# A change to a kernel

A Trainium2 kernel in raw Bass. Each change is traced through the code before it is run; then its result is given, and at the end why.

## The inputs

From the reference program:

~~~python
kernel_name = 'mk_seq_postln_d1_jaxref_r4_c45933'
_drawn_inputs = setup_inputs
def setup_inputs(seed: int=0):
    np.random.seed(seed)
    _w = jnp.asarray
    def _L0_attn_setup():
        import jax, jax.numpy as jnp
        import numpy as np
        K_FACTOR = 0.5
        key = jax.random.key(seed)
        k1, k2, k3, k4 = jax.random.split(key, 4)
        B, S, H, I = (1, 512, 1024, 2752)
        x = jax.random.normal(k1, (B, S, H), dtype=jnp.float32)
        w_gate = jax.random.normal(k2, (I, H), dtype=jnp.float32) * 0.02
        w_up = jax.random.normal(k3, (I, H), dtype=jnp.float32) * 0.02
        w_down = jax.random.normal(k4, (H, I), dtype=jnp.float32) * 0.02
        return {'x': x, 'w_gate': w_gate, 'w_up': w_up, 'w_down': w_down}
    _L0_attn_in = _L0_attn_setup()
    def _L0_ffn_setup():
        import jax, jax.numpy as jnp
        import numpy as np
        LORA_SCALING = 1.0 / 2.0
        def _qlora_linear(x, wq, A, B):
            w = jnp.tile(wq, (1, 4))
            base = x @ w.T
            lora = x @ A.T @ B.T
            return base + lora * LORA_SCALING
        key = jax.random.key(seed)
        ks = jax.random.split(key, 10)
        d, h, r = (1024, 2752, 2)
        return {'x': jax.random.normal(ks[0], (16, 1, d), dtype=jnp.float32), 'w1q': jax.random.normal(ks[1], (h, d // 4), dtype=jnp.float32) * 0.02, 'a1': jax.random.normal(ks[2], (r, d), dtype=jnp.float32) * 0.02, 'b1': jax.random.normal(ks[3], (h, r), dtype=jnp.float32) * 0.02, 'w3q': jax.random.normal(ks[4], (h, d // 4), dtype=jnp.float32) * 0.02, 'a3': jax.random.normal(ks[5], (r, d), dtype=jnp.float32) * 0.02, 'b3': jax.random.normal(ks[6], (h, r), dtype=jnp.float32) * 0.02, 'w2q': jax.random.normal(ks[7], (d, h // 4), dtype=jnp.float32) * 0.02, 'a2': jax.random.normal(ks[8], (r, h), dtype=jnp.float32) * 0.02, 'b2': jax.random.normal(ks[9], (d, r), dtype=jnp.float32) * 0.02}
    _L0_ffn_in = _L0_ffn_setup()
    _d = {'L0_attn_x': _L0_attn_in['x'], 'L0_attn_w_gate': _L0_attn_in['w_gate'], 'L0_attn_w_up': _L0_attn_in['w_up'], 'L0_attn_w_down': _L0_attn_in['w_down'], 'L0_ffn_w1q': _L0_ffn_in['w1q'], 'L0_ffn_a1': _L0_ffn_in['a1'], 'L0_ffn_b1': _L0_ffn_in['b1'], 'L0_ffn_w3q': _L0_ffn_in['w3q'], 'L0_ffn_a3': _L0_ffn_in['a3'], 'L0_ffn_b3': _L0_ffn_in['b3'], 'L0_ffn_w2q': _L0_ffn_in['w2q'], 'L0_ffn_a2': _L0_ffn_in['a2'], 'L0_ffn_b2': _L0_ffn_in['b2']}
    _x0 = _d['L0_attn_x']
    _d['L0_attn_x'] = jax.random.normal(jax.random.fold_in(jax.random.key(seed), 1), (2, 1024, 1024), dtype=_x0.dtype)
    del _x0
    return _d
def setup_inputs(seed=0):
    import zlib
    import numpy as np
    out = dict(_drawn_inputs(seed))
    spreads = {}
    factors = {'L0_ffn_a1': 8.0,
     'L0_ffn_b1': 8.0,
     'L0_ffn_a3': 8.0,
     'L0_ffn_b3': 8.0,
     'L0_ffn_a2': 8.0,
     'L0_ffn_b2': 8.0}
    for name, (base, spread) in spreads.items():
        noise = np.random.default_rng([zlib.crc32(name.encode()), seed]).standard_normal(out[name].shape)
        drawn = base * np.exp(spread * noise) if base else spread * noise
        out[name] = jnp.asarray(drawn.astype(out[name].dtype))
    for name, factor in factors.items():
        out[name] = (out[name] * factor).astype(out[name].dtype)
    return out
~~~

## The kernel

This version passes the check below. Parts that the changes do not touch are left out, as marked.

~~~python
from contextlib import ExitStack
import concourse.bass as bass
from concourse import mybir
F32 = mybir.dt.float32
F32R = mybir.dt.float32r
I8 = mybir.dt.int8
I32 = mybir.dt.int32
ALU = mybir.AluOpType
ACT = mybir.ActivationFunctionType
AX = mybir.AxisListType
P = 128
TOK, H, I = 2048, 1024, 2752
TB = 512
NB = TOK // TB
NT = TB // P
KH = H // P
CW = 512
WIDTHS = (CW, CW, CW, CW, 384, 320)
NJ = len(WIDTHS)
FIRST = [sum(WIDTHS[:j]) for j in range(NJ)]
assert sum(WIDTHS) == I
EW = 344
KEEP_FROM = I // 2
NC = -(-I // P)
TAIL = I - (NC - 1) * P
SQ = 32
GROUPS = P // SQ
RING = 5
SETS = [list(range(FIRST[j] // P, -(-(FIRST[j] + WIDTHS[j]) // P))) for j in range(NJ)]
ROUNDS = 6
BIG = 1.0e30
EPS = 1e-5
NG = NJ * KH
# ... lines 34 to 41 stand in the diff
KQ = HQ // P
IQ = I // Q4
CQ = -(-IQ // P)
LASTQ = IQ - (CQ - 1) * P
HALF = P // 2
PAIR = HALF + LASTQ
R = 2
LORA = 0.5
STEPS = (CQ - 1) * Q4 + Q4 // 2
IB = (CQ - 1) * Q4 * P + Q4 // 2 * PAIR
LR = 96
NW2 = 2 * CQ
UP = 32
QUAD = (0, UP, 2 * UP, 3 * UP)
# ... lines 56 to 61 stand in the diff
    return 0 if b == 0 else 2 * NG + (2 * NG + ND) * (b - 1)
def up_at(b):
    return NG if b == 0 else gate_at(b) + NG + ND
def down_at(b):
    return gate_at(b + 1) + (NG if b < NB - 1 else 0)
LAST_D = down_at(NB - 1)
USED2 = LAST_D + ND
def rows_of(c):
    return P if c < CQ - 1 else PAIR
def steps_of(c):
    return Q4 if c < CQ - 1 else Q4 // 2
def number(h, p, bb):
# ... lines 74 to 79 left out
class Steps:
    def __init__(self, eng, sem):
        self.eng, self.sem, self.base, self.n, self.outer = eng, sem, 0, 0, []
    def mark(self, ins):
        ins.then_inc(self.sem, 1)
# ... lines 85 to 88 left out
    def done_apart(self, passed):
        self.done()
        self.eng.sem_inc(passed, 1)
# ... lines 92 to 98 left out
def program(nc, xT, xtok, wg, wu, wd, w13, w2, a13, a2, b1, b3, b2, out):
    x1 = nc.dram_tensor("x1", (NB, P, NT, H), F32, kind="Internal").ap()
    with ExitStack() as ctx:
        def sem(name):
            return ctx.enter_context(nc.semaphore(name))
        room = 212600
        arena = ctx.enter_context(nc.sbuf_tensor("arena", [P, room], I8))
        start = nc.sbuf_base - room if nc.sbuf_base >= room else 0
        at = {"next": start}
        def sb(name, shape, dt, size, offset=None):
            n = size
            for d in shape[1:]:
                n *= d
            o = at["next"] if offset is None else offset
            if offset is None:
                at["next"] = -(-(o + n) // 32) * 32
                assert at["next"] <= start + room, (name, at["next"] - start)
# ... lines 116 to 125 stand in the diff
        xTl = sb("xTl", [P, KH, TB], F32R, 4)
        wh = sb("wh", [P, RING * CW], F32R, 4)
        wl = sb("wl", [P, RING * CW], F32R, 4)
        x_in_place = sb("x_in_place", [P, KH, TB], F32, 4, offset=at["xTl"])
        w_in_place = sb("w_in_place", [P, RING * CW], F32, 4, offset=at["wl"])
        sgn = sb("sgn", [P, NT, I], I8, 1)
        junkd = sb("junkd", [P, I], I8, 1)
        junka = sb("junka", [P, I // 2], I8, 1)
        ident = sb("ident", [P, P], F32, 4)
        y = sb("y", [P, NT, H], F32, 4, offset=at["hTh"] + YC * TB * 4)
        scr = sb("scr", [P, I // 2], F32, 4)
        mags = sb("mags", [P, NT, NJ], F32, 4)
# ... lines 138 to 161 left out
        def put(name, shape, dt):
# ... lines 163 to 167 left out
            return sb(name, shape, dt, 4, offset=o)
# ... lines 169 to 175 left out
        assert over["at"] <= at["hTh"]
        over["at"] = at["xTh"]
        w2l = put("w2l", [P, CQ, H], F32R)
        w2_in_place = sb("w2_in_place", [P, CQ, H], F32, 4, offset=at["w2l"])
        xa = put("xa", [P, 2, H], F32)
        assert over["at"] <= at["wh"]
        over["at"] = at["hTh"]
        xsh = put("xsh", [P, 2, KQ, TB], F32R)
        xsl = put("xsl", [P, 2, KQ, TB], F32R)
        lx = put("lx", [P, 2, TB], F32R)
        acc = put("acc", [P, 2, R, TB], F32)
        assert over["at"] <= at["y"]
        over["at"] = at["hTl"]
        hq0h = put("hq0h", [P, CQ, TB], F32R)
        hq0l = put("hq0l", [P, CQ, TB], F32R)
        hq1h = put("hq1h", [P, CQ, TB], F32R)
        w13l = put("w13l", [P, 2, 2, 512], F32R)
        assert over["at"] <= at["xTh"]
        over["at"] = at["wh"]
        hq1l = put("hq1l", [P, CQ, TB], F32R)
# ... lines 196 to 198 left out
        fold = (sb("fold0", [P, CQ, TB], F32, 4, offset=at["hq0l"]), sb("fold1", [P, CQ, TB], F32, 4, offset=at["hq1l"]))
        w13_in_place = sb("w13_in_place", [P, 2, 2, 512], F32, 4, offset=at["w13l"])
        ya = (sb("ya0", [P, 2, H], F32, 4, offset=at["w13l"]), sb("ya1", [P, 2, H], F32, 4, offset=at["w13h"]))
# ... lines 202 to 206 left out
        sg = put("sg", [P, 2, TB], F32)
        h2 = put("h2", [P, 2, TB], F32)
# ... lines 209 to 212 left out
        t2s = put("t2s", [P, TB], F32R)
        rest = put("rest", [P, TB], F32)
        sel = put("sel", [P, R, LR], F32)
        assert over["at"] <= at["mags"]
        halves = sb("halves", [P, KH // 2, P], F32, 4, offset=at["rest"])
        b2raw = sb("b2raw", [P, H], F32, 4, offset=at["t2s"])
        def down_done(name, h):
            c = (at[name] - at[h]) // (TB * 4)
            assert c <= YC
            return LAST_D + 2 * (NC - c)
# ... lines 223 to 232 left out
        hi_done, lo_done, pe_used = sem("hi_done"), sem("lo_done"), sem("pe_used")
# ... lines 234 to 236 left out
        squares_done, t_hi, t_lo = sem("squares_done"), sem("t_hi"), sem("t_lo")
        t_in = [sem(f"t_in{i}") for i in range(2)]
# ... lines 239 to 254 left out
            sem("qh_done"), sem("ql_done"), sem("e_done"), sem("e_evac"), sem("out_done"))
        y_in = [sem(f"y_in{i}") for i in range(2)]
        passed_dve, passed_pool, passed_pe, passed_sp = (
            sem("passed_dve"), sem("passed_pool"), sem("passed_pe"), sem("passed_sp"))
        exact_s = sem("exact_s")
        consts, dve_s, act_s, pool_s = sem("consts"), sem("dve_s"), sem("act_s"), sem("pool_s")
        block = ctx.enter_context(nc.Block())
        FRONT, BACK = slice(0, NT - 1), slice(NT - 1, NT)
        def ring(n, cols=CW):
            return slice(n % RING * CW, n % RING * CW + cols)
        def in_chunk(j, t):
            o = NT * FIRST[j] + t * width(j)
# ... lines 267 to 272 stand in the diff
                if n >= RING:
                    sp.wait_ge(pe_used, n - RING + 1)
                sp.sem_inc(passed_sp, 1)
                sp.dma_start(w_in_place[:, ring(n, cols)], src).then_inc(raw_in[n % RING], 16)
            def load_gu(w, base, i):
                load(base + i, w[i, :, 0:width(i // KH)], width(i // KH))
            def load_x(b, k):
                if b:
# ... lines 281 to 306 stand in the diff
                    if b and i < KH - 3:
                        load_x(b, i + 3)
# ... lines 309 to 324 stand in the diff
            load_up(0)
            for b in range(1, NB):
# ... lines 327 to 334 stand in the diff
            def load_w2(d):
                rows = rows_of(d // 2)
# ... lines 337 to 343 stand in the diff
                sp.wait_ge(b_zero, 2)
                for i, src in ((0, b1), (1, b3)):
                    r0 = UP * (2 * half + i) + R * g
                    sp.dma_start(braw[r0:r0 + R, :], src).then_inc(b_in, 16)
                r0 = 32 * g + R * half
                sp.dma_start(b2raw[r0:r0 + R, :], b2).then_inc(b_in, 16)
            def load_xa(b, t):
                sp.wait_ge(x1_out, 16 * NT * (b + 1))
                i = NT * b + t
                if i >= 2:
                    sp.sem_inc(passed_sp, 1)
                    sp.wait_ge(x1t_done, i - 1)
                sp.sem_inc(passed_sp, 1)
                sp.dma_start(xa[:, i % 2, :], x1[b, :, t, :]).then_inc(xa_in[i % 2], 16)
            def load_13(h, p):
                n = PAIRS * h + p
# ... lines 360 to 366 stand in the diff
                for w in range(2):
                    sp.sem_inc(passed_sp, 1)
                    sp.dma_start(w13_in_place[:, n % 2, w, :], w13[p, w, :, :]).then_inc(w13_in[n % 2][w], 16)
            def load_y(b):
                if b % 2 == 0:
                    sp.wait_ge(w13_used, PAIRS * (b // 2 + 1))
                    sp.sem_inc(passed_sp, 1)
                    for i in range(2):
                        sp.dma_start(ya[i][:, :, :], x1[b, :, 2 * i:2 * i + 2, :]).then_inc(y_in[0], 16)
                else:
                    if b == 1:
                        sp.wait_ge(x1_out, 16 * NT * NB)
                    else:
                        sp.wait_ge(out_done, 16 * NT * (b - 1))
                    sp.sem_inc(passed_sp, 1)
# ... lines 382 to 402 stand in the diff
            for i in range(2, 2 * NT):
                load_xa(i // NT, i % NT)
            for h in range(2):
                for p in range(2, PAIRS):
                    load_13(h, p)
                    if p == PAIRS - 2:
                        load_y(2 * h + 1)
                if h == 0:
                    load_xa(2, 0)
                    load_xa(2, 1)
                load_y(2 * h)
                if h == 0:
                    for i in range(2, 2 * NT):
                        load_xa(2 + i // NT, i % NT)
                    for p in range(2):
                        load_13(1, p)
            sp.wait_ge(out_done, 16 * NT * NB)
        @block.gpsimd
        def _(pool):
# ... lines 422 to 429 left out
            def less(hi, lo, landed, done):
                nc.gpsimd.tensor_tensor(lo, landed, hi.bitcast(F32), ALU.subtract).then_inc(done, 1)
            def low(n, hi, lo, landed):
                pool.wait_ge(hi_done, n + 1)
                less(hi, lo, landed, lo_done)
            def low_gu(base, i):
                s = ring(base + i, width(i // KH))
                low(base + i, wh[:, s], wl[:, s], w_in_place[:, s])
# ... lines 438 to 440 left out
            def low_d(b, d):
                n = down_at(b) + d
                s = ring(n)
                if D_ORDER[d // 2] < NC - 1:
                    low(n, wh[:, s], wl[:, s], w_in_place[:, s])
                else:
                    pool.wait_ge(lo_done, n)
                    low(n, wh[TAIL:P, s], wh[TAIL:P, s], w_in_place[TAIL:P, s])
# ... lines 449 to 453 left out
            def low_gate(b):
                for i in range(NG):
# ... lines 456 to 460 left out
            def inv_std(n, whole=slice(0, NT)):
# ... lines 462 to 464 left out
            for i in range(NG):
# ... lines 466 to 469 left out
            for b in range(1, NB):
# ... lines 471 to 473 left out
                for i in range(NG):
# ... lines 475 to 477 left out
            for d in range(ND):
                low_d(NB - 1, d)
                if d >= ND - NW2:
                    e = d - (ND - NW2)
                    c, sl, rows = e // 2, slice((e % 2) * 512, (e % 2 + 1) * 512), rows_of(e // 2)
# ... lines 483 to 514 left out
        def _(act):
            st = Steps(act, act_s)
            def high(landed, count, hi, piece):
                act.wait_ge(landed, count)
                nc.scalar.copy(hi, piece).then_inc(hi_done, 1)
            def high_ring(n, cols):
                high(raw_in[n % RING], 16 * (n // RING + 1), wh[:, ring(n, cols)], w_in_place[:, ring(n, cols)])
            def high_gu(base, i):
                high_ring(base + i, width(i // KH))
            def high_d(b, d):
                high_ring(down_at(b) + d, CW)
            def high_x(b, k):
                act.wait_ge(x_raw[k], 16 * b + 16)
                nc.scalar.copy(xTh[:, k, :], x_in_place[:, k, :]).then_inc(x_hi, 1)
            def evac(b, j):
                for t in range(NT):
                    if t < NT - 1:
                        act.wait_ge(g_done, 3 * NJ * b + 3 * j + t + 1)
                    else:
                        act.wait_ge(pe_used, gate_at(b) + KH * (j + 1))
                    if b == 1:
                        act.wait_ge(u_freed, 8 + 4 * j + t + 1)
                    dst = s0[:, in_chunk(j, t)] if b == 0 else v[:, t, cols(j)]
                    nc.scalar.activation(dst, banks[2 * t + j % 2][:, 0:width(j)], ACT.Silu).then_inc(g_freed, 1)
            def gate(b):
                for j in range(NJ):
                    for i in range(KH):
                        if j == 0:
                            high_x(b, i)
# ... lines 544 to 551 stand in the diff
                    for t in (2, 3):
                        for h in range(2):
                            st.done()
                            ins = nc.scalar.activation(junka[:, :], v[:, t, h * (I // 2):(h + 1) * (I // 2)], ACT.Sign,
                                                       bias=negt[:, t:t + 1], accum_out=ssum[:, t - 2, h:h + 1])
                            st.mark(ins)
                            if t == 2 or h == 0:
                                piece()
                    st.done()
# ... lines 561 to 576 stand in the diff
                act.wait_ge(nb_ready, b + 1)
                for t in range(NT):
                    norm_tile(t, y[:, t, :])
                for t in range(NT):
                    send_tile(b, t, y[:, t, :], x1[b, :, t, :], x1_out)
            def norm_tile(t, whole):
                nc.scalar.activation(whole, whole, ACT.Identity, scale=rstd[:, t:t + 1],
                                     bias=nbias[:, t:t + 1]).then_inc(norm_done, 1)
            def send_tile(n, t, whole, dst, sent):
                act.wait_ge(norm_done, NT * n + t + 1)
                act.dma_start(dst, whole).then_inc(sent, 16)
            def norm_x1(b, t):
# ... lines 589 to 593 left out
            def copy_u(j):
                for t in range(NT):
                    if t < NT - 1:
                        act.wait_ge(u_done, 3 * j + t + 1)
                    else:
                        act.wait_ge(pe_used, up_at(0) + KH * (j + 1))
                    nc.scalar.copy(w0[:, in_chunk(j, t)], banks[2 * t + j % 2][:, 0:width(j)]).then_inc(u0_copied, 1)
# ... lines 601 to 609 left out
                up_0(i)
            ahead = iter(range(RING, NG))
            search(0, lambda: up_0(next(ahead)), (2, 2, 2, 2, 2, 2))
            for i in ahead:
                up_0(i)
            def gate_1():
                for j in range(NJ):
                    for i in range(KH):
                        if j == 0:
                            high_x(1, i)
                        high_gu(gate_at(1), KH * j + i)
                        if i == 2 and j:
# ... lines 622 to 635 stand in the diff
                    high_d(b - 1, d)
                up(b)
            gate_1()
            down_then_up(1)
            for b in range(2, NB):
                gate(b)
# ... lines 642 to 651 stand in the diff
                    nc.scalar.mul(b2s[0:LR, :], b2raw[0:LR, :], LORA).then_inc(b_ready, 1)
                if d >= ND - NW2 - 2 and d < ND - 2:
                    e = d - (ND - NW2 - 2)
                    c, sl, rows = e // 2, slice((e % 2) * 512, (e % 2 + 1) * 512), rows_of(e // 2)
                    act.wait_ge(w2_raw[e], 16)
                    nc.scalar.copy(w2h[0:rows, c, sl], w2_in_place[0:rows, c, sl]).then_inc(w2_hi, 1)
            def high_13(h, p):
                n = PAIRS * h + p
                for w in range(2):
                    act.wait_ge(w13_in[n % 2][w], 16 * (n // 2 + 1))
                    if n == 0 and w == 0:
                        act.wait_ge(pe_used, USED2)
                    nc.scalar.copy(w13h[:, n % 2, w, :], w13_in_place[:, n % 2, w, :]).then_inc(w13_hi, 1)
            def turned_x(i):
# ... lines 666 to 669 left out
                for n in range(2):
                    bank = banks[4 * (i % 2) + 2 * n] if i < 2 * NT else banks[5 + n]
                    nc.scalar.copy(x1T[:, i % 2, 4 * n:4 * n + 4, :].rearrange("p k t -> p (k t)"), bank[:, :])\
                        .then_inc(x1t_ready, 1)
            def high_q(h, c, bb):
                rows = rows_of(c)
                act.wait_ge(f_done, FOLDS * h + 2 * c + bb + 1)
                nc.scalar.copy(hqh[bb][0:rows, c, :], fold[bb][0:rows, c, :]).then_inc(qh_done, 1)
# ... lines 678 to 730 left out
        def _(dve):
# ... lines 732 to 735 left out
            dve.sem_inc(g_freed, 8)
            dve.sem_inc(u_freed, 8)
            dve.wait_ge(consts, 2)
            def step(ins):
                st.mark(ins)
# ... lines 741 to 771 left out
            def search(b):
# ... lines 773 to 833 left out
                dve.sem_inc(passed_dve, 1)
# ... lines 835 to 837 left out
                with dve.Else():
                    dve.sem_inc(exact_s, EXACT)
# ... lines 840 to 889 left out
            def take_down(b1, n):
                dve.wait_ge(x_in, 16 * (b1 + 1))
                for t in range(NT):
                    if t < NT - 1:
                        dve.wait_ge(d_done, 6 * b1 + 3 * n + t + 1)
                    else:
                        dve.wait_ge(pe_used, down_at(b1) + ND - 1 + n)
# ... lines 897 to 899 left out
            def norm_sums(n, tile, tiles=range(NT), whole=slice(0, NT)):
# ... lines 901 to 905 left out
                if tiles[-1] == whole.stop - 1:
                    st.done()
                    if n:
                        dve.wait_ge(norm_done, NT * min(n, 2 * NB - 1))
                        dve.sem_inc(passed_dve, 1)
                    V.tensor_scalar(ve[:, whole], mv[:, whole, 1], EPS, None, ALU.add).then_inc(ve_ready, 1)
            def norm_bias(n, whole=slice(0, NT)):
# ... lines 913 to 923 left out
            def take_up(b):
                masked(b, 0)
                for j in range(NJ):
                    for t in range(NT):
                        s = v[:, t, cols(j)]
                        st.done()
                        if t < NT - 1:
                            dve.wait_ge(u_done, 3 * NJ * b + 3 * j + t + 1)
                        else:
                            dve.wait_ge(pe_used, up_at(b) + KH * (j + 1))
                        V.tensor_tensor(s, banks[2 * t + j % 2][:, 0:width(j)], s, ALU.mult).then_inc(u_freed, 1)
                    turn(b, j)
                    if j < NJ - 1:
# ... lines 937 to 966 stand in the diff
                    w = w0[:, in_chunk(j, t)]
                    dve.wait_ge(w0_ready, 4 * j + t + 1)
                    V.scalar_tensor_tensor(out=w, in0=v[:, t, cols(j)], scalar=tc[:, 0, t:t + 1], in1=w,
                                           op0=ALU.is_ge, op1=ALU.mult).then_inc(u_freed, 1)
            for k in range(KH):
                dve.wait_ge(x_hi, k + 1)
# ... lines 973 to 995 stand in the diff
            def fill(part, value):
                step(V.memset(part, value))
                st.done()
            V.memset(braw[:, :], 0.0).then_inc(b_zero, 1)
            V.memset(b2raw[0:LR, :], 0.0).then_inc(b_zero, 1)
            for part, new, old, n in ((split_b, (LORA, -1.0), (0.0, 1.0), 2 * R), (split_x, (1.0, -1.0), (0.0, 1.0), R)):
                for i in range(2):
                    fill(part[:, i:i + 1], old[i])
                    for p0 in QUAD:
                        fill(part[p0:p0 + n + R, i:i + 1], new[i])
                        fill(part[p0:p0 + n, i:i + 1], old[i])
            fill(sel[:, :, :], 0.0)
            for r in range(R):
                V.memset(sel[:, r, :].rearrange("p (g k) -> p g k", g=3)[:, :, r:r + 1], 1.0).then_inc(sel_ready, 1)
            dve.wait_ge(small_in, 16 * 2)
            dve.wait_ge(b_ready, 2)
            step(V.tensor_scalar(braw[0:LX, :], braw[0:LX, :], split_b[0:LX, 0:1], None, ALU.mult))
            st.done()
            V.scalar_tensor_tensor(out=b13[0:LX, :], in0=b13[0:LX, :].bitcast(F32), scalar=split_b[0:LX, 1:2],
# ... lines 1015 to 1020 left out
            def fold_x(b, t):
# ... lines 1022 to 1032 left out
                tt = slice(t * P, (t + 1) * P)
                step(V.tensor_copy(xsh[:, b % 2, :, tt], xf[:]))
                st.done()
                V.tensor_tensor(xsl[:, b % 2, :, tt], xf[:], xsh[:, b % 2, :, tt].bitcast(F32), ALU.subtract).then_inc(xs_ready, 1)
            def low_rank_x(b):
# ... lines 1038 to 1046 left out
                dve.sem_inc(l_ready, 1)
            def pair(h, p, bb):
# ... lines 1049 to 1056 left out
                if p % 2 == 0:
                    ins = V.tensor_tensor(total, h2[0:rows, 0, :], h2[0:rows, 1, :], ALU.add)
                else:
                    step(V.tensor_tensor(total, total, h2[0:rows, 0, :], ALU.add))
                    st.done()
                    ins = V.tensor_tensor(total, total, h2[0:rows, 1, :], ALU.add)
                if ends(p):
                    ins.then_inc(f_done, 1)
                else:
                    step(ins)
# ... lines 1067 to 1077 left out
            def sums_done():
                st.done()
                dve.sem_inc(acc_ready, 1)
# ... lines 1081 to 1104 left out
            def second(b):
                low_rank_h(b)
                last = b == NB - 1
                for t in range(NT):
# ... lines 1109 to 1114 left out
                    n = NB + b + (last and t == NT - 1)
                    norm_sums(n, lambda t: y_tile(b, t), [t], slice(0, NT) if not last else FRONT if t < NT - 1 else BACK)
                    if last and t == NT - 2:
                        norm_bias(n, FRONT)
                norm_bias(NB + b + last, BACK if last else slice(0, NT))
# ... lines 1120 to 1130 left out
        def _(pe):
            pe.wait_ge(consts, 2)
            def three(dst, ah, al, bh, bl, start, stop):
                nc.tensor.matmul(dst, ah, bh, start=start, stop=False)
                nc.tensor.matmul(dst, ah, bl, start=False, stop=False)
                return nc.tensor.matmul(dst, al, bh, start=False, stop=stop)
            def chunk(b, base, j, done, first_waits, takes_x=False):
                for i in range(KH):
# ... lines 1139 to 1143 left out
                    for t in range(NT):
                        if i == 0:
                            first_waits(t)
                        tt = slice(t * P, (t + 1) * P)
                        ins = three(banks[2 * t + j % 2][:, 0:width(j)], xTh[:, i, tt], xTl[:, i, tt], wh[:, w],
                                    wl[:, w], i == 0, i == KH - 1)
                        if i == KH - 1 and t < NT - 1:
                            ins.then_inc(done, 1)
                    ins.then_inc(pe_used, 1)
            def silu_taken(b, n):
                pe.wait_ge(g_freed, 4 * NJ * (b + 1) + n)
                pe.sem_inc(passed_pe, 1)
            def copied(n):
                pe.wait_ge(u0_copied, n)
            def taken_up(b, n):
                pe.wait_ge(u_freed, 8 + 4 * NJ * b + n)
                pe.sem_inc(passed_pe, 1)
# ... lines 1161 to 1176 left out
                for j in range(NJ):
                    chunk(0, up_at(0), j, u_done,
                          lambda t: silu_taken(0, 4 * j + t + 1) if j < 2 else copied(4 * (j - 2) + t + 1))
            def up(b):
                def waits(j, t):
                    if j < 2:
                        pe.wait_ge(d_evac, 8 * (b - 1) + 4 * j + t + 1)
                        pe.sem_inc(passed_pe, 1)
                    pe.wait_ge(u_freed, 4 * NJ * b + 4 * j + t + 1)
                for j in range(NJ):
                    chunk(b, up_at(b), j, u_done, lambda t: waits(j, t))
            def down(b, bank_waits):
# ... lines 1189 to 1208 stand in the diff
            for i in range(24):
                nc.tensor.transpose(banks[7][:, 0:P], ident[:, :], ident[:, :])
            gate(0)
            up_0()
            for b in range(1, NB):
                if b == 1:
                    gate_1()
                else:
                    gate(b)
                down(b - 1, lambda t, n: silu_taken(b, 4 * n + t + 1))
                up(b)
            down(NB - 1, lambda t, n: taken_up(NB - 1, 4 * (NJ - 2 + n) + t + 1))
            def turn_x(i):
# ... lines 1222 to 1230 left out
                for k in range(KH):
                    bank = banks[4 * (i % 2) + 2 * (k // 4)] if i < 2 * NT else banks[5 + k // 4]
                    ins = nc.tensor.transpose(bank[:, (k % 4) * P:(k % 4 + 1) * P],
                                              xa[:, i % 2, k * P:(k + 1) * P], ident[:, :])
                ins.then_inc(x1t_done, 1)
            def low_rank(i):
# ... lines 1237 to 1239 left out
                pe.sem_inc(passed_pe, 1)
                if t == 0:
# ... lines 1242 to 1245 left out
                    pe.sem_inc(passed_pe, 1)
                for k in range(KH):
                    ins = nc.tensor.matmul(bank[0:LX, t * P:(t + 1) * P], a13s[:, k, :], x1T[:, i % 2, k, :],
                                           start=k == 0, stop=k == KH - 1)
                ins.then_inc(t1_done, 1)
            def pair(h, p, bb):
                s, c, rows, n = number(h, p, bb), p // 2, rows_of(p // 2), PAIRS * h + p
                if p == 0:
                    pe.wait_ge(xs_ready, NT * (2 * h + bb + 1))
                    pe.sem_inc(passed_pe, 1)
                    if bb == 0:
                        pe.wait_ge(l_ready, 2 * h + 1)
                        pe.sem_inc(passed_pe, 1)
# ... lines 1259 to 1265 left out
                    pe.sem_inc(passed_pe, 1)
                xh, xl = xsh[:, bb, :, :], xsl[:, bb, :, :]
                for w in range(2):
                    if bb == 0:
                        pe.wait_ge(w13_lo, 2 * n + w + 1)
                        pe.sem_inc(passed_pe, 1)
                    if p:
                        pe.wait_ge((s_done, h_done)[w], s - 1)
                        pe.sem_inc(passed_pe, 1)
                    for i in range(2):
                        if h and p == bb == 0:
                            pe.wait_ge(e_evac, 4 * NT - 3 + 2 * w + i)
                            pe.sem_inc(passed_pe, 1)
                        if p == 0 and bb == w == i == 1:
                            pe.wait_ge(l_ready, 2 * h + 2)
                            pe.sem_inc(passed_pe, 1)
                        dst = banks[4 * (s % 2) + 2 * w + i][0:rows, :]
                        for k in range(KQ):
                            mm = slice(k * 256 + i * P, k * 256 + i * P + rows)
                            ins = three(dst, w13h[:, n % 2, w, mm], w13l[:, n % 2, w, mm], xh[:, k, :], xl[:, k, :],
                                        k == 0, False)
                if bb == 1:
                    ins.then_inc(w13_used, 1)
                for i in range(2):
                    mm = slice((2 * p + i) * P, (2 * p + i) * P + rows) if p < PAIRS - 1 else \
                        slice(2 * p * P + i * rows, 2 * p * P + (i + 1) * rows)
                    for w, done in enumerate((gg_done, uu_done)):
# ... lines 1293 to 1295 left out
            def low_rank_h(b):
                pe.wait_ge(acc_ready, b + 1)
                pe.sem_inc(passed_pe, 1)
# ... lines 1299 to 1302 left out
                pe.sem_inc(passed_pe, 1)
                for r in range(R):
                    ins = nc.tensor.matmul(banks[4][0:LR, :], sel[:, r, :], acc[:, b % 2, r, :], start=r == 0, stop=r == R - 1)
                ins.then_inc(t2_done, 1)
            def down_2(b, t):
# ... lines 1308 to 1312 left out
                pe.sem_inc(passed_pe, 1)
                tt = slice(t * P, (t + 1) * P)
                for n in range(2):
                    w = slice(n * 512, (n + 1) * 512)
                    for c in range(CQ):
                        rows = rows_of(c)
                        if t == n == 0 and (c == CQ - 1 or c == 0):
                            pe.wait_ge(ql_done, FOLDS * h + 2 * (CQ - 1) + bb + (c == CQ - 1))
                            pe.sem_inc(passed_pe, 1)
                        three(banks[2 * (t % 2) + n][:, :], hqh[bb][0:rows, c, tt], hql[bb][0:rows, c, tt], w2h[0:rows, c, w],
# ... lines 1323 to 1330 left out
                if t == 0:
                    pe.wait_ge(t2_ready, b + 1)
                    pe.sem_inc(passed_pe, 1)
                for n in range(2):
                    nc.tensor.matmul(banks[2 * (t % 2) + n][:, :], t2s[0:LR, tt], b2s[0:LR, n * 512:(n + 1) * 512],
# ... lines 1336 to 1352 left out
def kernel(L0_attn_x, L0_attn_w_gate, L0_attn_w_up, L0_attn_w_down, L0_ffn_w1q, L0_ffn_a1, L0_ffn_b1, L0_ffn_w3q,
# ... lines 1354 to 1358 left out
    def turned(a):
        return np.ascontiguousarray(np.asarray(a).T)
    xT = np.ascontiguousarray(x.reshape(NB, TB, KH, P).transpose(0, 3, 2, 1)).reshape(NB, P, KH * TB)
    xtok = np.ascontiguousarray(x.reshape(NB, NT, GROUPS, SQ, H).transpose(0, 1, 3, 2, 4)).reshape(NB, P, NT, H)
    def by_piece(w):
        w = np.asarray(w).T.reshape(KH, P, I)
        out = np.zeros((NG, P, CW), w.dtype)
# ... lines 1366 to 1386 left out
    a2 = by_step(turned(L0_ffn_a2))
# ... lines 1388 to 1392 left out
    w2t = turned(L0_ffn_w2q)
    w2[:CQ - 1] = w2t[:(CQ - 1) * P].reshape(CQ - 1, P, H)
    for at in (0, HALF):
        w2[CQ - 1, at:at + LASTQ] = w2t[(CQ - 1) * P:]
    a13 = np.zeros((LX, KH, P), a2.dtype)
    for i, a in enumerate((L0_ffn_a1, L0_ffn_a3, L0_ffn_a1, L0_ffn_a3)):
        for g in range(3):
            a13[UP * i + R * g:UP * i + R * (g + 1)] = np.asarray(a).reshape(R, KH, P)
    arrays = {"in_xT": xT, "in_xtok": xtok, "in_wg": by_piece(L0_attn_w_gate), "in_wu": by_piece(L0_attn_w_up),
              "in_wd": np.concatenate([turned(L0_attn_w_down), turned(L0_attn_w_down)[I - TAIL:]]), "in_w13": pieces.reshape(PAIRS, 2, P, KQ * 2 * P), "in_w2": w2,
              "in_a13": np.ascontiguousarray(a13.transpose(2, 1, 0)), "in_a2": a2p,
              "in_b1": low_b(L0_ffn_b1), "in_b3": low_b(L0_ffn_b3), "in_b2": turned(L0_ffn_b2)}
# ... lines 1405 to 1409 left out
    y = r.results[0]["out_y"].reshape(NB, NT, SQ, GROUPS, H).transpose(0, 1, 3, 2, 4)
    return np.ascontiguousarray(y).reshape(2, 1024, 1024)
~~~

## The check

Each version is built for the chip and then run in the instruction-level simulator with its race detector on. The run must end, and the outputs must be finite and agree with the reference within bounds. A version can fail by a data race, a semaphore race, a deadlock, NaN or inf, wrong values, a read of memory that it has not written, or a refusal by the build. The simulator fills memory that was never written with NaN and refuses most reads of bytes that still belong to an earlier tile.

## Change 1, to the kernel above

~~~diff
--- before.py
+++ after.py
@@ -34,8 +34,10 @@
 ND = 2 * NC
 Y_ROWS = NT * H // TB
 YC = NC - Y_ROWS
-SETS_Y = next(j for j in range(NJ) if SETS[j][-1] >= YC)
-D_ORDER = list(range(SETS[NJ - 2][0] - 1, YC - 1, -1)) + SETS[NJ - 2][::-1] + SETS[NJ - 1][::-1] + list(range(YC - 1, -1, -1))
+J_Y = next(j for j in range(NJ) if SETS[j][-1] >= YC)
+J_ORDER = list(range(J_Y, NJ)) + list(range(J_Y - 1, -1, -1))
+D_ORDER = [c for j in J_ORDER for c in SETS[j][::-1]]
+Y_USED = 2 * (NC - SETS[J_Y][0])
 assert TAIL == P // 2 and sorted(D_ORDER) == list(range(NC))
 Q4 = 4
 HQ = H // Q4
@@ -56,6 +58,14 @@
 LX = QUAD[-1] + 3 * R
 PAIRS = STEPS // 2
 FOLDS = 2 * CQ
+SENT_0 = (16, 20, 24, 32, 36, 43)
+CAST_0 = (21, 25, 29, 37, 41, 47)
+def sent_at(b, n):
+    first = SENT_0 if b == 0 else [KH * (j + 2) - 1 for j in range(NJ)]
+    return [(j, n - f) for j, f in enumerate(first) if f <= n < f + GROUPS]
+def cast_at(b, n):
+    first = CAST_0 if b == 0 else [KH * (j + 2) + 2 for j in range(NJ)]
+    return [(j, n - f) for j, f in enumerate(first) if f <= n < f + NT]
 def width(j):
     return WIDTHS[j]
 def gate_at(b):
@@ -116,10 +126,10 @@
             at[name] = o
             return nc.alloc_sbuf_tensor_at(name, shape, dt, offset=o)
         v = sb("v", [P, NT, I], F32, 4)
-        hTh = sb("hTh", [P, NC, TB], F32R, 4)
-        hTl = sb("hTl", [P, NC, TB], F32R, 4)
-        squares = sb("squares", [P, NC, GROUPS, P], F32, 4, offset=at["hTh"])
-        landed = sb("landed", [P, NC, TB], F32, 4, offset=at["hTl"])
+        hTh = sb("hTh", [P, NC * TB], F32R, 4)
+        hTl = sb("hTl", [P, NC * TB], F32R, 4)
+        squares = sb("squares", [P, NC * TB], F32, 4, offset=at["hTh"])
+        landed = sb("landed", [P, NC * TB], F32, 4, offset=at["hTl"])
         s0 = sb("s0", [P, NT * I], F32, 4, offset=at["hTh"])
         w0 = sb("w0", [P, NT * I], F32, 4, offset=at["hTl"])
         xTh = sb("xTh", [P, KH, TB], F32R, 4)
@@ -267,6 +277,14 @@
             return slice(o, o + width(j))
         def cols(j):
             return slice(FIRST[j], FIRST[j] + width(j))
+        def h_part(h, j, g):
+            n = len(SETS[j]) * P
+            o = SETS[j][0] * TB + g * n
+            return h[:, o:o + n]
+        def h_tile(h, c, g):
+            j = next(j for j in range(NJ) if c in SETS[j])
+            m = c - SETS[j][0]
+            return h_part(h, j, g)[:, m * P:(m + 1) * P]
         @block.sync
         def _(sp):
             def load(n, src, cols):
@@ -281,26 +299,21 @@
                     sp.wait_ge(pe_used, gate_at(b) - KH + k + 1)
                 sp.sem_inc(passed_sp, 1)
                 sp.dma_start(x_in_place[:, k, :], xT[b, :, k * TB:(k + 1) * TB]).then_inc(x_raw[k], 16)
-            def send_squares(b, j, half):
-                c = slice(SETS[j][0], SETS[j][-1] + 1)
-                sp.wait_ge(squares_done, NT * (NJ * b + j + 1))
-                sp.sem_inc(passed_sp, 1)
-                for g in range(2 * half, 2 * half + 2):
+            def send_squares(b, n):
+                for j, g in sent_at(b, n):
+                    if g == 0:
+                        sp.wait_ge(squares_done, NT * (NJ * b + j + 1))
+                        sp.sem_inc(passed_sp, 1)
                     for a in range(GROUPS):
-                        sp.dma_start(landed[SQ * a:SQ * (a + 1), c, g * P:(g + 1) * P],
-                                     squares[SQ * g:SQ * (g + 1), c, a, :]).then_inc(t_in[j % 2], 16)
+                        sp.dma_start(h_part(landed, j, g)[SQ * a:SQ * (a + 1), :],
+                                     h_part(squares, j, a)[SQ * g:SQ * (g + 1), :]).then_inc(t_in[j % 2], 16)
             def load_gate(b):
                 for i in range(NG):
                     load_gu(wg, gate_at(b), i)
-                    j = i // KH
-                    if b == 1 and j and i % KH in (5, 6):
-                        send_squares(0, j - 1, i % KH - 5)
-                    if b == 1 and i >= NG - 1:
-                        send_squares(0, NJ - 1, 0)
-                    if b >= 2 and i in (0, 1):
-                        send_squares(b - 1, NJ - 2, i)
-                    if b >= 2 and i in (KH, KH + 1):
-                        send_squares(b - 1, NJ - 1, i - KH)
+                    if b == 1:
+                        send_squares(0, i)
+                    if b >= 2:
+                        send_squares(b - 1, NG + i)
                     if b == 0 and i < KH // 2:
                         load_x(0, 2 * i)
                         load_x(0, 2 * i + 1)
@@ -309,16 +322,15 @@
             def load_up(b):
                 for i in range(NG):
                     load_gu(wu, up_at(b), i)
-                    j = i // KH
-                    if b and j >= 2 and i % KH < 2:
-                        send_squares(b, j - 2, i % KH)
+                    if b:
+                        send_squares(b, i)
                     if b < NB - 1 and i >= NG - 3:
                         load_x(b + 1, i - (NG - 3))
             def load_d(b, d):
                 c, n = D_ORDER[d // 2], d % 2
                 load(down_at(b) + d, wd[c * P:(c + 1) * P, n * 512:(n + 1) * 512], CW)
             def x_tiles(b):
-                sp.wait_ge(pe_used, down_at(b) + 2 * Y_ROWS)
+                sp.wait_ge(pe_used, down_at(b) + Y_USED)
                 sp.sem_inc(passed_sp, 1)
                 sp.dma_start(y[:, :, :], xtok[b, :, :, :]).then_inc(x_in, 16)
             load_gate(0)
@@ -327,8 +339,6 @@
                 load_gate(b)
                 for d in range(ND):
                     load_d(b - 1, d)
-                    if b == 1 and d == 0:
-                        send_squares(0, NJ - 1, 1)
                     if d == 28:
                         x_tiles(b - 1)
                 load_up(b)
@@ -337,7 +347,7 @@
                 sp.dma_start(w2_in_place[0:rows, d // 2, (d % 2) * 512:(d % 2 + 1) * 512],
                              w2[d // 2, 0:rows, (d % 2) * 512:(d % 2 + 1) * 512]).then_inc(w2_raw[d], 16)
             def load_small():
-                sp.wait_ge(t_hi, NC * NB)
+                sp.wait_ge(t_hi, NT * NJ * NB)
                 sp.dma_start(a13s[:, :, :], a13).then_inc(small_in, 16)
                 sp.dma_start(a2raw[:, :, :], a2).then_inc(small_in, 16)
             def load_b(g, half):
@@ -360,7 +370,7 @@
                 if n >= 2:
                     sp.wait_ge(w13_used, n - 1)
                 else:
-                    sp.wait_ge(pe_used, LAST_D + 2 * Y_ROWS)
+                    sp.wait_ge(pe_used, LAST_D + Y_USED)
                 if h and p < 2:
                     sp.sem_inc(passed_sp, 1)
                     sp.wait_ge(out_done, 16 * NT * (2 * h - 1))
@@ -382,21 +392,18 @@
                     sp.dma_start(y[:, :, :], x1[b, :, :, :]).then_inc(y_in[1], 16)
             for d in range(ND):
                 load_d(NB - 1, d)
-                if d in (0, 1):
-                    send_squares(NB - 1, NJ - 2, d)
-                if d in (3, 4):
-                    send_squares(NB - 1, NJ - 1, d - 3)
+                send_squares(NB - 1, NG + d)
                 if d == 5:
                     sp.wait_ge(pe_used, LAST_D)
                 if 5 <= d < 5 + 2 * NW2 and d % 2:
                     load_w2((d - 5) // 2)
-                if d == 8:
+                if 12 <= d < 18:
+                    load_b((d - 12) // 2, d % 2)
+                if d == 18:
                     load_small()
-                if 10 <= d < 16:
-                    load_b((d - 10) // 2, d % 2)
-                if d in (14, 16):
-                    load_xa(0, (d - 14) // 2)
-                if d == 24:
+                if d in (20, 22):
+                    load_xa(0, (d - 20) // 2)
+                if d == 26:
                     x_tiles(NB - 1)
             for p in range(2):
                 load_13(0, p)
@@ -544,8 +551,8 @@
                         high_gu(gate_at(b), KH * j + i)
                         if i == 2 and j:
                             evac(b, j - 1)
-                        if b >= 2 and j < 2 and i == 1:
-                            turned(b - 1, NJ - 2 + j)
+                        if b >= 2:
+                            turned(b - 1, NG + KH * j + i)
             def search(b, piece, behind):
                 for r in range(ROUNDS):
                     act.wait_ge(probe, ROUNDS * b + r + 1)
@@ -561,16 +568,16 @@
                     act.sem_inc(signs, 1)
                     for _ in range(behind[r]):
                         piece()
-            def turned(b, j):
-                act.wait_ge(t_in[j % 2], 16 * GROUPS * GROUPS * (NJ // 2 * b + j // 2 + 1))
-                for c in SETS[j]:
-                    nc.scalar.copy(hTh[:, c, :], landed[:, c, :]).then_inc(t_hi, 1)
+            def turned(b, n):
+                for j, g in cast_at(b, n):
+                    if g == 0:
+                        act.wait_ge(t_in[j % 2], 16 * GROUPS * GROUPS * (NJ // 2 * b + j // 2 + 1))
+                    nc.scalar.copy(h_part(hTh, j, g), h_part(landed, j, g)).then_inc(t_hi, 1)
             def up(b):
                 for j in range(NJ):
                     for i in range(KH):
                         high_gu(up_at(b), KH * j + i)
-                        if i == 1 and j >= 2:
-                            turned(b, j - 2)
+                        turned(b, KH * j + i)
                     if j == 1:
                         norm(b - 1)
             def norm(b):
@@ -622,14 +629,13 @@
                             evac(1, j - 1)
                         if i == 2 and j == 0:
                             copy_u(NJ - 1)
-                        if j and i == KH - 1:
-                            turned(0, j - 1)
+                        turned(0, KH * j + i)
             def down_then_up(b):
                 for d in range(3):
                     high_d(b - 1, d)
+                    if b == 1:
+                        turned(0, NG + d)
                 evac(b, NJ - 1)
-                if b == 1:
-                    turned(0, NJ - 1)
                 ahead = iter(range(3, ND))
                 search(b, lambda: high_d(b - 1, next(ahead)), (1, 2, 2, 1, 1, 1))
                 for d in ahead:
@@ -642,10 +648,7 @@
                 down_then_up(b)
             for d in range(ND):
                 high_d(NB - 1, d)
-                if d == 1:
-                    turned(NB - 1, NJ - 2)
-                if d == 6:
-                    turned(NB - 1, NJ - 1)
+                turned(NB - 1, NG + d)
                 if d == 29:
                     act.wait_ge(b_in, 16 * 18)
                     nc.scalar.mul(b13[0:LX, :], braw[0:LX, :], LORA).then_inc(b_ready, 1)
@@ -937,30 +940,34 @@
                         masked(b, j + 1)
                     if j == 0:
                         norm_bias(b - 1)
-                    turned(b, j)
+                    else:
+                        turned(b, j - 1)
+                if b == NB - 1:
+                    turned(b, NJ - 1)
             def turn(b, j):
-                if b and j == SETS_Y:
+                if b and j == J_Y:
                     dve.wait_ge(x1_out, 16 * NT * b)
                     dve.sem_inc(passed_dve, 1)
+                o, n = SETS[j][0] * TB, len(SETS[j]) * TB
+                into = squares[:, o:o + n].rearrange("p (a c u) -> p c a u", a=GROUPS, u=P)
                 for t in range(NT):
                     dve.wait_ge(u_freed, 8 + 4 * NJ * b + 4 * j + t + 1)
                     src = w0[:, in_chunk(j, t)] if b == 0 else v[:, t, cols(j)]
                     full, tt = width(j) // P, slice(SQ * t, SQ * (t + 1))
-                    c = SETS[j][0]
-                    ins = V.transpose(squares[:, c:c + full, :, tt],
+                    ins = V.transpose(into[:, 0:full, :, tt],
                                       src[:, 0:full * P].rearrange("p (c a u) -> p c a u", a=GROUPS, u=SQ))
                     if width(j) % P:
                         step(ins)
                         for a in range(0, GROUPS, 2):
-                            ins = V.transpose(squares[:, NC - 1, a:a + 2, tt],
+                            ins = V.transpose(into[:, full, a:a + 2, tt],
                                               src[:, full * P:width(j)].rearrange("p (a u) -> p a u", u=SQ))
                             if not a:
                                 step(ins)
                     ins.then_inc(squares_done, 1)
             def turned(b, j):
-                for c in SETS[j]:
-                    dve.wait_ge(t_hi, NC * b + c + 1)
-                    V.tensor_tensor(hTl[:, c, :], landed[:, c, :], hTh[:, c, :].bitcast(F32),
+                for g in range(NT):
+                    dve.wait_ge(t_hi, NT * (NJ * b + j) + g + 1)
+                    V.tensor_tensor(h_part(hTl, j, g), h_part(landed, j, g), h_part(hTh, j, g).bitcast(F32),
                                     ALU.subtract).then_inc(t_lo, 1)
             def mask_w0(j):
                 for t in range(NT):
@@ -973,23 +980,26 @@
                 V.tensor_tensor(xTl[:, k, :], x_in_place[:, k, :], xTh[:, k, :].bitcast(F32), ALU.subtract).then_inc(x_lo, 1)
             take_gate_0()
             search(0)
-            mask_w0(0)
-            turn(0, 0)
+            for j in range(2):
+                mask_w0(j)
+                turn(0, j)
             for j in range(NJ - 2):
                 take_gate(1, j)
-                turned(0, j)
-                mask_w0(j + 1)
-                turn(0, j + 1)
-            mask_w0(NJ - 1)
-            turn(0, NJ - 1)
+                mask_w0(j + 2)
+                turn(0, j + 2)
+                if j:
+                    turned(0, j - 1)
+            turned(0, NJ - 3)
             take_gate(1, NJ - 2)
             turned(0, NJ - 2)
+            turned(0, NJ - 1)
             take_gate(1, NJ - 1)
-            turned(0, NJ - 1)
             for b in range(1, NB):
                 if b > 1:
                     for j in range(NJ):
                         take_gate(b, j)
+                        if j == 0:
+                            turned(b - 1, NJ - 1)
                 search(b)
                 norm_sums(b - 1, lambda t: y[:, t, :])
                 take_up(b)
@@ -1189,20 +1199,21 @@
                 for d in range(ND):
                     c, n = D_ORDER[d // 2], d % 2
                     pe.wait_ge(lo_done, down_at(b) + d + 1)
-                    if n == 0:
-                        pe.wait_ge(t_lo, NC * b + c + 1)
+                    j = next(j for j in range(NJ) if c == SETS[j][-1]) if any(c == m[-1] for m in SETS) else None
+                    if n == 0 and j is not None:
+                        pe.wait_ge(t_lo, NT * (NJ * b + j + 1))
                         pe.sem_inc(passed_pe, 1)
                     w = ring(down_at(b) + d)
                     for t in range(NT):
                         if d < 2:
                             bank_waits(t, n)
-                        tt = slice(t * P, (t + 1) * P)
+                        hi, lo = h_tile(hTh, c, t), h_tile(hTl, c, t)
                         dst, first, last = banks[2 * t + n][:, :], d < 2, d >= ND - 2
                         if c < NC - 1:
-                            ins = three(dst, hTh[:, c, tt], hTl[:, c, tt], wh[:, w], wl[:, w], first, last)
+                            ins = three(dst, hi, lo, wh[:, w], wl[:, w], first, last)
                         else:
-                            nc.tensor.matmul(dst, hTh[:, c, tt], wh[:, w], start=first, stop=False)
-                            ins = nc.tensor.matmul(dst, hTl[:, c, tt], wh[:, w], start=False, stop=last)
+                            nc.tensor.matmul(dst, hi, wh[:, w], start=first, stop=False)
+                            ins = nc.tensor.matmul(dst, lo, wh[:, w], start=False, stop=last)
                         if last and t < NT - 1:
                             ins.then_inc(d_done, 1)
                     ins.then_inc(pe_used, 1)
~~~

### Trace

1. Hunks in order.
 - `D_ORDER`, `J_Y`, `Y_USED`: chunk order of the down product, and the `pe_used` count that frees `y`.
 - `SENT_0`, `CAST_0`, `sent_at`, `cast_at`: piece numbers at which squares are sent (SP) and cast (ACT), one group g at a time.
 - `hTh`, `hTl`, `squares`, `landed` become flat `[P, NC*TB]`; `h_part` and `h_tile` index them by set and group.
 - SP: `send_squares(b, n)`, `x_tiles`, `load_small`, `load_13`, and new trips for `load_b`, `load_small`, `load_xa` and `x_tiles` in the last down loop. Semaphores `t_in`, `squares_done`, `pe_used`, `t_hi`, `b_zero`.
 - ACT: `turned(b, n)` in gate, up, `down_then_up` and the last loop; `t_hi` now counts groups.
 - DVE: `turned`, `turn`, the block 0 order, and `turned` one set later in `take_up`.
 - PE: `t_lo` wait once per set, operands from `h_tile`.

2. Constants. NC = 22, TAIL = 64, NG = 48, ND = 44, YC = 14. SETS are 0-3, 4-7, 8-11, 12-15, 16-18, 19-21. `J_Y` = 3 and `J_ORDER` = 3,4,5,2,1,0. `D_ORDER` = 15..12, 18..16, 21..19, 11..0, which is a permutation of 22. `Y_USED` = 2*(22-12) = 20: sets 3, 4 and 5 take 8+6+6 = 20 pieces. `y` starts at flat row 14, inside set 3 groups 2 and 3, so all of set 3 must be read first. It is within the 20.

3. Layout. In `turn`, `"p (a c u) -> p c a u"` puts group a at o + a*n with n = len*128. `h_part(squares, j, a)` reads o + a*n. The DMA sends partitions 32g..32g+31 of part a to partitions 32a..32a+31 of part g. `h_tile(h, c, t)` takes 128 columns m of part t. For chunk 21, m = 2, and the two `into[:, full, a:a + 2, tt]` transposes write all four groups. The names agree. Source and destination sides each have 32 partitions and 512 or 384 columns.

4. Block 0 overlay. `w0` chunk j starts at 4*FIRST[j], which for j = 5 is 9728; set 5 starts at 19*512 = 9728. The landed parts of set j therefore cover only w0's chunk j, plus the tail past it for j = 5. The send waits `squares_done` at 4*(j+1), after the transposes have read w0. This closes.

5. Schedule for block 0. Set 5 is sent at n = 43..46 and cast at 47..50. Gate 1 covers n up to 47, and `down_then_up` calls `turned(0, NG + d)` for d = 0, 1, 2, which are 48..50. All four groups are cast, so `t_hi` reaches 24.

6. Schedule for blocks 1 and 2. Sets 0..5 are sent from n = 15, 23, 31, 39, 47, 55, and cast from 18, 26, 34, 42, 50, 58. The last two continue into the next gate: sent at i = -1..2 and 7..10, cast at i = 2..5 and 10..13. DVE's `turned(b-1, NJ-1)` follows `take_gate(b, 0)`. ACT's `evac(b, 0)` stands at j = 1, i = 2, which is piece 10, just before the first cast. No cycle in the printed lines.

7. PE waits. Chunks 15, 18, 21, 11, 7 and 3 are the first of their set in `D_ORDER`, and each waits for `t_lo` at 4*(6b + j + 1). `t_lo` follows DVE order j = 0..5, so the count names the right set. Pieces 0 (set 3), 8 (set 4) and 14 (set 5) wait. In block 3 set 4 is cast at d = 2..5 and set 5 at d = 10..13. Loading piece 13 needs `pe_used` only at LAST_D + 9, which PE reaches without set 5. This closes as far as the ring goes.

8. `down_done` still returns `LAST_D + 2 * (NC - c)`. Under the grouped layout `acc`, at row 10 of `hTh`, shares bytes with all of set 2, read until 28 pieces, while the formula gives 24. Does something write `acc` that early? No printed line calls it, so this stays open and carries no weight.

9. The last SP loop. `if 12 <= d < 18: load_b((d - 12) // 2, d % 2)`, and `load_b` begins `sp.wait_ge(b_zero, 2)`. Who raises `b_zero`? DVE: `V.memset(braw[:, :], 0.0).then_inc(b_zero, 1)` and the `b2raw` memset. Both stand after the loop whose last call is `take_up(3)`, and `take_up` now ends with `if b == NB - 1: turned(b, NJ - 1)`.

10. That `turned(3, 5)` runs `dve.wait_ge(t_hi, NT * (NJ * b + j) + g + 1)` = 4*(18+5)+g+1 = 93, 94, 95, 96. Total `t_hi` increments are 4 groups * 6 sets * 4 blocks = 96, so the last wait needs the very last cast.

11. Where is that cast? ACT runs `high_d(NB - 1, d)` and then `turned(NB - 1, NG + d)`. For j = 5, `first` = 8*7+2 = 58, so g = 0, 1, 2, 3 fall at n = 58..61, which is d = 10, 11, 12, 13. Group 3 comes after `high_d(3, 13)`, which waits `raw_in[n % RING]` for piece LAST_D + 13.

12. Who loads piece 13? SP at trip d = 13, `load_d(NB - 1, 13)`. On trip d = 12 SP has loaded piece 12, found nothing in `sent_at(3, 60)` (set 5 was sent at d = 7..10), and entered `load_b(0, 0)`. SP is stopped at `b_zero` >= 2 before trip 13.

13. Can another order break the cycle? SP waits for DVE's memsets, DVE waits for `t_hi` = 96, ACT waits for piece 13 in `raw_in`, and piece 13 follows SP's wait in program order. DVE is strict FIFO per the Trainium skill's TensorE page, and its wait stands ahead of the memsets. `raw_in` for that slot is raised only by `load`: piece 13's count is 16 more than piece 8's. In the earlier code the last cast stood at d = 6 and the first `load_b` at d = 10, so no such ring existed.

14. Remaining places. `load_small` at d = 18 waits `t_hi` >= 96, and all casts end at d = 13, so it adds no cycle of its own. `x_tiles` at d = 26 waits LAST_D + 20, while loading piece 26 already needs 22. `load_w2` is unmoved. The float32r casts and subtractions keep their engines and memories, and tile sizes are unchanged.

15. Weighing. The cycle in steps 9 to 13 is certain on every schedule: SP holds at `b_zero` on trip 12 while ACT needs trip 13's load for the fourth group of set 5. The open point on `down_done` could only matter later, after the last down product has advanced past its first pieces. The forecast is a hang in the last block's down product.

Verdict before the run: it deadlocks (chance of passing: 4 in 100).

### Result

The version deadlocked.

~~~text
DeadlockException: Deadlock detected!
simulate(): machine quiescent with 54 timeline(s) still parked — deadlock:
  core 0 I-18199: parked on SemWait { wait: SyncWait { sync_type: semaphore, id: 134, ant_name: Some("lo_done"), wait_mode: sem_ge_imm, wait_value: Some(530), wait_reg: None }, receive_overhead_ns: 29 }
  core 0 I-2247: parked on SemWait { wait: SyncWait { sync_type: semaphore, id: 161, ant_name: Some("b_zero"), wait_mode: sem_ge_imm, wait_value: Some(2), wait_reg: None }, receive_overhead_ns: 0 }
  core 0 I-3765: parked on SemWait { wait: SyncWait { sync_type: semaphore, id: 133, ant_name: Some("hi_done"), wait_mode: sem_ge_imm, wait_value: Some(530), wait_reg: None }, receive_overhead_ns: 35 }
  core 0 I-5813: parked on SemWait { wait: SyncWait { sync_type: semaphore, id: 104, 
~~~

## Trying a fix

Step 12 found it: I-2247, parked on `b_zero` >= 2, is `load_b(0, 0)` at trip 12; `hi_done` and `lo_done` 530 lack piece LAST_D + 13. Sending must follow trip 13. Step 8's `down_done` also needs the containing set's first chunk. The message is cut after id 104.

~~~diff
--- before.py
+++ after.py
@@ -230,5 +230,5 @@
             c = (at[name] - at[h]) // (TB * 4)
             assert c <= YC
-            return LAST_D + 2 * (NC - c)
+            return LAST_D + 2 * (NC - max(s[0] for s in SETS if s[0] <= c))
         def y_tile(b, t):
             return ya[t // 2][:, t % 2, :] if b % 2 == 0 else y[:, t, :]
@@ -398,6 +398,6 @@
                 if 5 <= d < 5 + 2 * NW2 and d % 2:
                     load_w2((d - 5) // 2)
-                if 12 <= d < 18:
-                    load_b((d - 12) // 2, d % 2)
+                if 14 <= d < 20:
+                    load_b((d - 14) // 2, d % 2)
                 if d == 18:
                     load_small()
~~~

Pieces 13 and 14 are loaded before SP waits for `b_zero`, so ACT reaches the last cast and DVE its memsets. The six calls end at trip 19, before ACT's `b_in` wait at piece 29. `down_done` rises from 24 to 28 for `acc` and from 32 to 36 for `hq0l`. A left-out caller inside the piece loop could stall on the larger count, and an unseen overlay may still race; both seem less likely than a pass. Chance of passing: 72 in 100.

The patched version passed the check.

The pass confirms that moving `load_b` breaks the ring; the patched version was not run on a chip. It cures: the ring is gone, and the six `load_b` calls come two trips later. "Sending must follow trip 13" is too strong: `load_d` comes first in a trip, so trip 13 would do, as would `turned(3, 5)` placed after both memsets. The `down_done` counts fit the grouped layout, but no printed line calls it and no run tested that hunk alone.

## Why change 1 failed

The rule, from the code, is that a wait cannot be met by an increment that itself needs something issued after that wait in the same queue, directly or through other queues. Before the change the last cast stood at d = 6 and the first `load_b` at d = 10, and `b_zero` depended on no piece loaded later. A chip would hang too: the Trainium skill's page on debugging hangs names unsatisfiable semaphore waits as a cause, and its TensorE page calls the DVE queue strict FIFO.

The trace in hindsight. The forecast was right, and steps 9 to 13 decided it: their numbers recount.

In step 8, `acc` "shares bytes with all of set 2" holds chunk by chunk, not byte by byte. Set 2 fills rows 8 to 11 and `acc` starts at row 10, so it overlaps groups 2 and 3 of that set, half its bytes, and every chunk of the set has columns in those two groups. The counts 24 against 28 in that step are correct.

Whether a write comes that early rests on left-out lines. The failing run stopped too soon to show it.

To carry over. When a change moves a wait, or delays work that an increment stands behind, follow the wait to its increment, list what must finish first on every queue on the way, and check that none of it needs an instruction that stands after the wait in its own queue.
